# A change to a kernel

A Trainium2 kernel in raw Bass. Each change is traced through the code before it is run; then its result is given, and at the end why.

## The inputs

From the reference program:

~~~python
kernel_name = 'mk_sandwich_d1_jaxref_r8_ccd3b9'
~~~

The reference program's inputs, by name, type and shape:

~~~text
L0_attn_x: float32 [2, 1024, 128]
L0_attn_Wqkv: float32 [384, 128]
L0_attn_Wproj: float32 [128, 128]
L0_attn_bproj: float32 [128]
L0_ffn_Wqkv: float32 [6, 128, 3072]
L0_ffn_q_scale: float32 [6, 64]
L0_ffn_k_scale: float32 [6, 64]
L0_ffn_Wo: float32 [6, 1024, 128]
L0_ffn_ln_g: float32 [6, 128]
L0_ffn_ln_b: float32 [6, 128]
L0_ffn_W1: float32 [6, 128, 682]
L0_ffn_b1: float32 [6, 682]
L0_ffn_W2: float32 [6, 341, 128]
L0_ffn_b2: float32 [6, 128]
~~~

## The kernel

This version passes the check below. Parts that the changes do not touch are left out, as marked.

~~~python
from contextlib import ExitStack
import concourse.bass as bass
from concourse import mybir
F32 = mybir.dt.float32
BF16 = mybir.dt.bfloat16
I32 = mybir.dt.int32
ALU = mybir.AluOpType
ACT = mybir.ActivationFunctionType
AX = mybir.AxisListType
P = 128
B, N, D = 2, 1024, 128
T = B * N
GT = 512
NG = T // GT
NT = T // P
EPS = 1e-5
H1, D1 = 16, 8
QT = N // P
DEPTH, HEADS, DH, WIN = 6, 16, 64, 32
INNER = HEADS * DH
NC = INNER // P
F = 341
# ... lines 23 to 36 left out
SIDE_RING = 3
# ... lines 38 to 40 left out
        for kind, g in side_steps(s):
# ... lines 42 to 49 left out
SIDE_KINDS = ("xT", "mean0", "var0", "oT", "proj", "mean1", "var1", "mean2", "var2")
def first_attention(nc, c, x, wqkv, wproj, bproj, weights):
    with ExitStack() as ctx:
        sb = lambda n, s, d=F32: ctx.enter_context(nc.sbuf_tensor(n, s, d))
        sem = lambda n: ctx.enter_context(nc.semaphore(n))
        side = ctx.enter_context(nc.psum_tensor("side_ps", [P, SIDE_RING, GT], F32))
# ... lines 56 to 61 left out
        qkv = sb("qkv", [P, 4, 3, D1, H1])
        qk_prod = sb("qk_prod", [P, 2, D1, H1, H1])
        pv_prod = sb("pv_prod", [P, 2, H1, D1, H1])
        prob = sb("prob", [P, 2, H1, H1])
        nmax, den = sb("nmax", [P, 2, H1]), sb("den", [P, 2, H1])
        o_tok = sb("o_tok", [P, 2, TPG, D])
        x_loaded, w_loaded, const_loaded = sem("x_loaded"), sem("w_loaded"), sem("p_const_loaded")
        cleared, cast_ready, wT_filled, wT_ready = sem("p_cleared"), sem("cast_ready"), sem("wT_filled"), sem("wT_ready")
        filled = {kind: sem(f"p_{kind}_filled") for kind in SIDE_KINDS}
        drained = [sem(f"side{s}_drained") for s in range(SIDE_RING)]
        sq_ready, log_ready = sem("p_sq_ready"), sem("p_log_ready")
# ... lines 73 to 81 left out
        def slot(kind, g):
            return SIDE_PLACE[kind, g] % SIDE_RING
        def read(kind, g):
            return drained[slot(kind, g)], SIDE_PLACE[kind, g] // SIDE_RING + 1
        def unit(kind, g):
            return side[:, slot(kind, g), :]
        def norm_index(r, g):
            return norms.index((f"mean{r}", g))
        def cols(g):
            return slice(g * GT, (g + 1) * GT)
# ... lines 92 to 103 left out
        with nc.Block() as block:
            @block.sync
            def _(sp):
                for h in range(4):
                    sp.dma_start(xin[:, 4 * h:4 * h + 4, :], x_rows[:, 4 * h:4 * h + 4, :]).then_inc(x_loaded, 16)
# ... lines 109 to 114 stand in the diff
                weights.load_wo(sp, 0)
                weights.load_ffn(sp, 0)
# ... lines 117 to 123 stand in the diff
                pool.wait_ge(cleared, 1)
                nc.gpsimd.memset(c.eps[:], EPS).then_inc(cleared, 1)
                pool.wait_ge(cleared, 2)
                nc.gpsimd.memset(c.xsA[:], 0.0).then_inc(cleared, 1)
                pool.wait_ge(cleared, 3)
                def scale0(g):
                    pool.wait_ge(*read("var0", g))
                    if g >= 2:
                        pool.wait_ge(qkv_filled, TPG * (g - 1))
                    nc.gpsimd.tensor_tensor(xn[:, g % 2, :], xc[:, norm_index(0, g) % 3, :], sd[:, norm_index(0, g) % 3, :],
                                            ALU.mult).then_inc(xn_ready, 1)
# ... lines 135 to 174 left out
            def _(act):
# ... lines 176 to 244 left out
            def _(dve):
# ... lines 246 to 271 left out
                def values(t):
# ... lines 273 to 280 left out
                    nc.vector.tensor_reduce(den[:, t % 2, :], prob[:, t % 2, :, :], AX.X, ALU.add).then_inc(den_ready, 1)
                    dve.wait_ge(den_ready, t + 1)
                    nc.vector.reciprocal(den[:, t % 2, :], den[:, t % 2, :]).then_inc(rec_ready, 1)
                def outputs(t):
# ... lines 285 to 288 left out
                    nc.vector.tensor_reduce(num(t), pv_prod[:, t % 2, :, :, :], AX.X, ALU.add).then_inc(num_ready, 1)
                    dve.wait_ge(num_ready, t + 1)
                    dve.wait_ge(rec_ready, t + 1)
                    if t >= 2 * TPG:
                        dve.wait_ge(filled["oT"], t // TPG - 1)
                    nc.vector.tensor_tensor(o_tok[:, t // TPG % 2, t % TPG, :].rearrange("p (h d) -> p h d", h=H1), num(t),
                                            den[:, t % 2, :, None].broadcast_to([P, H1, D1]), ALU.mult).then_inc(o_ready, 1)
# ... lines 296 to 301 stand in the diff
                        scores(s)
                    if 0 <= s - 1 < NT:
                        soft(s - 1)
                    if 0 <= s - 2 < NT:
                        outputs(s - 2)
                    if 0 <= s - 1 < NT:
                        values(s - 1)
# ... lines 309 to 315 stand in the diff
                    k = SIDE_PLACE[kind, g]
                    if k >= SIDE_RING:
                        pe.wait_ge(drained[k % SIDE_RING], k // SIDE_RING)
                def project(t):
# ... lines 320 to 324 left out
                def mean(r, g):
                    if r == 0:
                        pe.wait_ge(*read("xT", g))
                    elif r == 1:
                        pe.wait_ge(*read("proj", g))
# ... lines 330 to 354 left out
                for s in range(STEPS):
# ... lines 356 to 369 left out
                    for kind, g in side_steps(s):
# ... lines 371 to 374 left out
                        elif kind == "oT":
# ... lines 376 to 379 left out
                            m.then_inc(filled["oT"], 1)
                        elif kind == "proj":
                            pe.wait_ge(*read("oT", g))
                            free("proj", g)
                            nc.tensor.matmul(unit("proj", g), wpT[:], oT[:, g % 2, :], start=True, stop=True).then_inc(filled["proj"], 1)
def shift_copy(nc, src, dst, g):
    col = xcol(g * GT)
# ... lines 387 to 417 stand in the diff
        eng.dma_start(self.w1[:], w1[layer]).then_inc(loaded, 16)
        for part in range(2):
            for i, (off, sz) in enumerate(FCH):
                src = b1[layer, part * F + off:part * F + off + sz].rearrange("(p q) -> p q", q=1)
                eng.dma_start(self.b1[0:sz, part, i:i + 1], src).then_inc(loaded, 16)
        for i, (off, sz) in enumerate(FCH):
            eng.dma_start(self.w2[0:sz, i, :], w2[layer, off:off + sz, :]).then_inc(loaded, 16)
LT = NT
# ... lines 426 to 438 stand in the diff
def pe_order():
    order = []
    for i in range(LAST):
        for kind in STEP:
            n = group_at(i, kind) if kind in ("W", "mean", "var", "h", "y") else tile_at(i, kind)
            if n is not None:
# ... lines 445 to 451 stand in the diff
        s = min(range(RING), key=lambda r: (free[r], r))
        where[kind, n] = (s, used[s])
# ... lines 454 to 460 stand in the diff
        sem = lambda n: ctx.enter_context(nc.semaphore(n))
# ... lines 462 to 469 stand in the diff
        nm, rs = sb("nmax_l", [P, 2, 2, NC]), sb("rsum", [P, 2, NC, 2])
        pT = sb("pT", [P, NC, P])
        oT = sb("oT_grp", [P, NC, GT])
# ... lines 473 to 484 stand in the diff
        xsF_ready, fsq_ready, fln_ready, rsd_ready, norm_ready, xn_ready, gelu_ready, xsA_ready = (sem(n) for n in (
            "xsF_ready", "f_sq_ready", "f_ln_ready", "f_rsd_ready", "f_norm_ready", "f_xn_ready", "gelu_ready", "xsA_ready"))
        def slot(kind, n):
            return WHERE[kind, n][0]
        def read(kind, n):
            return drained[slot(kind, n)], WHERE[kind, n][1] + 1
        def unit(kind, n):
            return ring[:, slot(kind, n), :]
        def tile_col(n):
# ... lines 494 to 499 stand in the diff
            @block.sync
            def _(sp):
                def move(n, dst, w, src, half, of):
                    sp.dma_start(vw[dst, n % 2, w, :, :], v[src, of % 2, half, :, :]).then_inc(windows_ready[n % 2], 16)
                def build_windows(n):
                    sp.wait_ge(*read("v", n))
                    if n >= 2:
                        sp.wait_ge(filled["O"], n - 1)
                    if n == 0:
                        sp.wait_ge(v_cleared, 1)
                    for half in range(2):
                        lo = 64 * half
                        move(n, slice(lo, lo + WIN), 0, slice(P - WIN, P), half, n + 1)
# ... lines 513 to 523 stand in the diff
                    if t == 2 and layer:
                        sp.wait_ge(filled["W"], layer * NG)
                        wt.load_wo(sp, layer)
                    if t == 5 and layer:
                        sp.wait_ge(*read("y", layer * NG - 1))
                        wt.load_ffn(sp, layer)
            @block.gpsimd
            def _(pool):
                def tables(layer):
# ... lines 533 to 560 stand in the diff
                nc.gpsimd.memset(v[P - WIN:, 1, :, :, :], 0.0).then_inc(v_cleared, 1)
                pool.wait_ge(v_cleared, 1)
                def each(body, n):
# ... lines 564 to 574 stand in the diff
            def _(act):
                def evacuate(kind, n, out, in_=None):
                    act.wait_ge(filled[kind], n + 1)
                    nc.scalar.activation(out, unit(kind, n) if in_ is None else in_, ACT.Copy).then_inc(drained[slot(kind, n)], 1)
# ... lines 579 to 598 stand in the diff
                        act.wait_ge(filled["S"], n)
                    else:
                        act.wait_ge(kT_cleared, 1)
                    act.wait_ge(filled["kT"], n + 1)
                    nc.scalar.activation(kT[:, :, n % 2, WIN:], src, ACT.Copy)
                    lead = src[:, :, P - WIN:] if (n + 1) % QT else c.xsA[:, None, 0:XPAD].broadcast_to([P, NC, WIN])
                    nc.scalar.activation(kT[:, :, (n + 1) % 2, 0:WIN], lead, ACT.Copy).then_inc(drained[slot("kT", n)], 1)
                def values(n):
                    if n >= 2:
                        act.wait_ge(filled["O"], n - 1)
                    if n >= 1:
# ... lines 610 to 616 stand in the diff
                        act.wait_ge(filled["O"], n)
                    evacuate("PT", n, pT[:].rearrange("p c t -> p (c t)"))
                def out_columns(n):
                    if n % TPG == 0 and n:
                        act.wait_ge(filled["W"], n // TPG)
                    evacuate("O", n, oT[:, :, (n % TPG) * P:(n % TPG + 1) * P],
                             unit("O", n).rearrange("p (c t) -> p c t", c=NC))
                def ffn_square(g):
                    act.wait_ge(*read("mean", g))
                    nc.scalar.activation(sd[:], xn[:], ACT.Square).then_inc(fsq_ready, 1)
                def ffn_rstd(g):
                    act.wait_ge(filled["var"], g + 1)
                    nc.scalar.activation(sd[:], unit("var", g)[:, 0:GT], ACT.Ln, bias=c.eps[:, 0:1]).then_inc(fln_ready, 1)
                    act.wait_ge(fln_ready, g + 1)
                    nc.scalar.activation(sd[:], sd[:], ACT.Exp, scale=-0.5).then_inc(drained[slot("var", g)], 1)
                def gelu(ch, g):
                    m, sz = g * len(FCH) + ch, FCH[ch][1]
                    act.wait_ge(filled[f"h{ch}"], g + 1)
                    act.wait_ge(wt.ffn_loaded, (g // NG + 1) * wt.FFN)
                    if m >= 2:
                        act.wait_ge(*read(f"h{(m - 2) % len(FCH)}", (m - 2) // len(FCH)))
                    nc.scalar.activation(gl[0:sz, m % 2, :], unit(f"h{ch}", g)[0:sz, 0:GT], ACT.Gelu,
                                         bias=wt.b1[0:sz, 1, ch:ch + 1]).then_inc(gelu_ready, 1)
# ... lines 640 to 643 left out
                def each(body, n):
                    if n is not None:
                        body(n)
                nc.scalar.preload_act_table_set("natural_log_exp_and_others")
                for i in range(LAST):
# ... lines 649 to 691 stand in the diff
                    dve.wait_ge(nm_ready, n + 1)
                    if n >= 2:
                        dve.wait_ge(filled["PT"], n - 1)
                        dve.wait_ge(rs_ready, n - 1)
                    nc.vector.tensor_tensor(prob[:, n % 2].rearrange("p c r k -> p r c k"), by_rc(unit("S", n)),
                                            nm[:, n % 2, :, :, None].broadcast_to([P, 2, NC, 2 * WIN]), ALU.add).then_inc(drained[slot("S", n)], 1)
                def sums(n):
# ... lines 699 to 701 left out
                    nc.vector.tensor_reduce(rs[:, n % 2], prob[:, n % 2], AX.X, ALU.add).then_inc(rs_ready, 1)
                    dve.wait_ge(rs_ready, n + 1)
                    nc.vector.reciprocal(rs[:, n % 2], rs[:, n % 2]).then_inc(rr_ready, 1)
                def add_attention(g):
                    cols = slice((g % NG) * GT, (g % NG + 1) * GT)
                    dve.wait_ge(filled["W"], g + 1)
                    nc.vector.tensor_tensor(c.xT[:, cols], unit("W", g)[:, 0:GT], c.xT[:, cols], ALU.add).then_inc(drained[slot("W", g)], 1)
# ... lines 709 to 715 left out
                    nc.vector.tensor_tensor(xn[:], c.xsF[:, col:col + GT], unit("mean", g)[:, 0:GT],
                                            ALU.subtract).then_inc(drained[slot("mean", g)], 1)
# ... lines 718 to 723 left out
                def gate(ch, g):
# ... lines 725 to 728 left out
                    nc.vector.scalar_tensor_tensor(hh[0:sz, ch, :], unit(f"h{ch}", g)[0:sz, GT:], wt.b1[0:sz, 0, ch:ch + 1],
                                                   gl[0:sz, m % 2, :], ALU.add, ALU.mult).then_inc(drained[slot(f"h{ch}", g)], 1)
                def add_ffn(g):
                    cols = slice((g % NG) * GT, (g % NG + 1) * GT)
                    dve.wait_ge(filled["y"], g + 1)
                    nc.vector.scalar_tensor_tensor(c.xT[:, cols], unit("y", g)[:, 0:GT], wt.b2[:, 0:1], c.xT[:, cols],
                                                   ALU.add, ALU.add).then_inc(drained[slot("y", g)], 1)
                    dve.wait_ge(*read("y", g))
                    if g < GROUPS - NG:
                        shift_copy(nc, c.xT, c.xsA, g % NG).then_inc(xsA_ready, 1)
                def gates(g):
                    for ch in range(len(FCH)):
                        gate(ch, g)
                def each(body, n):
# ... lines 743 to 753 stand in the diff
                    each(soft, tile_at(i, "S"))
                    each(gates, group_at(i, "h"))
            @block.tensor
            def _(pe):
                def window(n, j, r):
                    half = slice(64 * r, 64 * r + 64)
                    if j % 2 == 0:
                        return vw[half, n % 2, j // 2, :, :]
                    return v[half, n % 2, r, :, :] if j == 1 + 2 * r else vw[half, n % 2, 2, :, :]
                for kind, n in ORDER:
                    s, uses = WHERE[kind, n]
                    if uses:
# ... lines 766 to 780 stand in the diff
                            pe.wait_ge(wt.v_loaded[layer % 2], (layer // 2 + 1) * wt.V)
                        wv = wt.qkv[:, layer % 2, 2 * INNER:].rearrange("p (c r d) -> p r c d", r=2, c=NC)
# ... lines 783 to 793 stand in the diff
                            rows = first_tile if j == 0 else 0
                            for r in range(2):
                                half = slice(64 * r, 64 * r + 64)
# ... lines 797 to 803 stand in the diff
                                for j in range(WPT):
                                    m = nc.tensor.matmul(
                                        ps[32 * j:32 * j + 32, r * GT + ch * 64:r * GT + ch * 64 + 64],
                                        qT[64 * r:64 * r + 64, ch, 32 * j:32 * j + 32],
                                        kT[64 * r:64 * r + 64, ch, n % 2, 32 * j:32 * j + 64],
                                        start=False, stop=(ch == NC - 1), skip_group_check=True)
# ... lines 810 to 813 left out
                    elif kind == "O":
                        for part in ("PT", "v"):
                            pe.wait_ge(*read(part, n))
# ... lines 817 to 848 left out
def finish(nc, c, out):
    with ExitStack() as ctx:
        sb = lambda n, s, d=F32: ctx.enter_context(nc.sbuf_tensor(n, s, d))
        sem = lambda n: ctx.enter_context(nc.semaphore(n))
        ps = ctx.enter_context(nc.psum_tensor("fin_ps", [P, 8, GT], F32))
        xc, sd, z, rows = (sb(n, [P, T]) for n in ("e_xc", "e_sd", "e_z", "e_rows"))
        mean_filled, xc_ready, sq_ready, var_filled, log_ready, sd_ready = (sem(f"e_{n}") for n in (
            "mean_filled", "xc", "sq", "var_filled", "log", "sd"))
        y_ready, z_ready, zT_filled, rows_ready, stored = (sem(n) for n in ("y_ready", "z_ready", "zT_filled", "rows_ready", "out_stored"))
        with nc.Block() as block:
            @block.sync
            def _(sp):
# ... lines 861 to 866 left out
            def _(pe):
# ... lines 868 to 883 left out
            def _(act):
# ... lines 885 to 905 left out
            def _(pool):
                for g in range(NG):
                    pool.wait_ge(sd_ready, g + 1)
                    nc.gpsimd.tensor_tensor(grp(z)(g), grp(xc)(g), grp(sd)(g), ALU.mult).then_inc(y_ready, 1)
            @block.vector
            def _(dve):
                for g in range(NG):
                    dve.wait_ge(mean_filled, g + 1)
                    nc.vector.tensor_tensor(grp(xc)(g), grp(c.xT)(g), ps[:, g, :], ALU.subtract).then_inc(xc_ready, 1)
                for g in range(NG):
# ... lines 916 to 935 stand in the diff
def constants():
    import numpy as np
    f = np.float32
    half = np.arange(0, DH, 2, dtype=f)
    inv = (f(1.0) / np.power(f(10000.0), half / f(DH))).astype(f)
    t = np.arange(N, dtype=f)
    ang = (t[:, None] * inv[None, :]).astype(f)
    base = ((half + f(0.4 * DH)) / f(1.4 * DH)).astype(f)
    power = ((t - f(N // 2)) / f(WIN // 2)).astype(f)
# ... lines 945 to 957 stand in the diff
    import numpy as _np
    import concourse.bacc as _bacc
    from concourse import mybir as _mybir
# ... lines 961 to 968 stand in the diff
    args.append(nc.dram_tensor("out", (B, N, D), _mybir.dt.float32, kind="ExternalOutput").ap())
    program(nc, *args)
    r = _run(nc, [arrays], core_ids=[0])
    return r.results[0]["out"]
~~~

## The check

Each version is built for the chip and then run in the instruction-level simulator with its race detector on. The run must end, and the outputs must be finite and agree with the reference within bounds. A version can fail by a data race, a semaphore race, a deadlock, NaN or inf, wrong values, a read of memory that it has not written, or a refusal by the build. The simulator fills memory that was never written with NaN and refuses most reads of bytes that still belong to an earlier tile. The race detector takes semaphore waits and drains, with what follows from them, as order. Queue order serves between TensorE's matmuls and transposes, except in the row-tile case below; on another engine it does not order a compute instruction's write after an earlier compute instruction's read, whatever the distance. It also counts as data races, when nothing orders them, two engines on one PSUM bank and 32-partition quadrant, reads included; two matmuls from different row tiles of one tiling mode into one bank and quadrant; and two Pool instructions in which different Q7 cores both read or both write the same 16 partitions, the cores being counted from each operand's start partition. A wait on an engine's compute instruction covers its earlier compute instructions. Most reads of SBUF or PSUM bytes last written under another tensor's name are refused, padding included.

## Change 1, to the kernel above

~~~diff
--- before.py
+++ after.py
@@ -109,6 +109,8 @@
                 sp.dma_start(wp_in[:], wproj).then_inc(w_loaded, 16)
                 sp.dma_start(bp[:], bproj.rearrange("(p o) -> p o", o=1)).then_inc(w_loaded, 16)
                 sp.dma_start(c.rope[:], c.rope_dram).then_inc(const_loaded, 16)
+                sp.dma_start(c.ropeT[:], c.ropeT_dram).then_inc(const_loaded, 16)
+                sp.dma_start(c.qs[:], c.qs_dram).then_inc(const_loaded, 16)
                 weights.load_scales(sp, 0)
                 for part in range(3):
                     weights.load_qkv(sp, 0, part)
@@ -117,7 +119,7 @@
                 weights.load_scales(sp, 1)
                 for part in range(3):
                     weights.load_qkv(sp, 1, part)
-                sp.wait_ge(const_loaded, 16)
+                sp.wait_ge(const_loaded, 48)
             @block.gpsimd
             def _(pool):
                 nc.gpsimd.memset(c.ones_d[:], 1.0 / D).then_inc(cleared, 1)
@@ -296,6 +298,7 @@
                 dve.wait_ge(w_loaded, 80)
                 nc.vector.tensor_copy(c.identb[:], c.ident[:]).then_inc(cast_ready, 1)
                 nc.vector.tensor_copy(c.mask[:], c.mask32[:]).then_inc(cast_ready, 1)
+                nc.vector.tensor_reduce(c.quarters[:], c.ident[:].rearrange("p (h d) -> p h d", h=4), AX.X, ALU.add).then_inc(cast_ready, 1)
                 centre(0, 0)
                 for s in range(STEPS):
                     if s < NT:
@@ -309,7 +312,7 @@
                     for kind, g in side_steps(s):
                         if kind[:4] == "mean":
                             centre(int(kind[4]), g)
-                dve.wait_ge(cast_ready, 2)
+                dve.wait_ge(cast_ready, 3)
             @block.tensor
             def _(pe):
                 def free(kind, g):
@@ -387,31 +390,30 @@
     nc.vector.tensor_copy(dst[0:64, col:col + GT], src[0:64, g * GT:(g + 1) * GT])
     return nc.vector.tensor_copy(dst[64:P, col + 1:col + 1 + GT], src[64:P, g * GT:(g + 1) * GT])
 class Weights:
-    SCALES, QK, V, WO, FFN = 32, 32, 16, 64, 16 * 13
-    def __init__(self, nc, ctx, wqkv, qs, ks, wo, lg, lb, w1, b1, w2, b2):
+    SCALES, QK, V, WO, FFN = 16, 32, 16, 64, 16 * 13
+    def __init__(self, nc, ctx, wqkv, ks, wo, lg, lb, w1, b1, w2, b2):
         sb = lambda n, s, d=F32: ctx.enter_context(nc.sbuf_tensor(n, s, d))
-        self.dram = (wqkv, qs, ks, wo, lg, lb, w1, b1, w2, b2)
+        self.dram = (wqkv, ks, wo, lg, lb, w1, b1, w2, b2)
         self.qkv, self.wo = sb("w_qkv", [P, 2, 3 * INNER]), sb("w_o", [P, NC, D])
-        self.scales = sb("qk_scales", [P, 2, 2, DH])
+        self.scales = sb("k_scales", [P, 2, DH])
         self.lg, self.lb, self.b2 = sb("ln_g", [P, 1]), sb("ln_b", [P, 1]), sb("b2", [P, 1])
         self.w1, self.b1, self.w2 = sb("w1", [P, 2 * F]), sb("b1", [P, 2, len(FCH)]), sb("w2", [P, len(FCH), D])
         self.scales_loaded, self.qk_loaded, self.v_loaded = (
             [ctx.enter_context(nc.semaphore(f"{n}{b}")) for b in range(2)] for n in ("w_scales_loaded", "w_qk_loaded", "w_v_loaded"))
         self.wo_loaded, self.ffn_loaded = (ctx.enter_context(nc.semaphore(n)) for n in ("w_o_loaded", "w_ffn_loaded"))
     def load_scales(self, eng, layer):
-        for i, t in enumerate(self.dram[1:3]):
-            eng.dma_start(self.scales[:, layer % 2, i, :], t[layer:layer + 1, :].broadcast_to([P, DH])).then_inc(self.scales_loaded[layer % 2], 16)
+        eng.dma_start(self.scales[:, layer % 2, :], self.dram[1][layer:layer + 1, :].broadcast_to([P, DH])).then_inc(self.scales_loaded[layer % 2], 16)
     def load_qkv(self, eng, layer, part):
         cols = slice(part * INNER, (part + 1) * INNER)
         loaded = (self.v_loaded if part == 2 else self.qk_loaded)[layer % 2]
         eng.dma_start(self.qkv[:, layer % 2, cols], self.dram[0][layer, :, cols]).then_inc(loaded, 16)
     def load_wo(self, eng, layer):
-        src = self.dram[3][layer].rearrange("(m a r d) o -> a r d m o", a=2, r=2, d=DH)
+        src = self.dram[2][layer].rearrange("(m a r d) o -> a r d m o", a=2, r=2, d=DH)
         for a in range(2):
             for r in range(2):
                 eng.dma_start(self.wo[64 * a:64 * a + 64, 4 * r:4 * r + 4, :], src[a, r]).then_inc(self.wo_loaded, 16)
     def load_ffn(self, eng, layer):
-        lg, lb, w1, b1, w2, b2 = self.dram[4:]
+        lg, lb, w1, b1, w2, b2 = self.dram[3:]
         loaded = self.ffn_loaded
         for dst, src in ((self.lg, lg), (self.lb, lb), (self.b2, b2)):
             eng.dma_start(dst[:], src[layer].rearrange("(p q) -> p q", q=1)).then_inc(loaded, 16)
@@ -426,13 +428,15 @@
 TILES = DEPTH * LT
 GROUPS = DEPTH * NG
 RING = 4
-LATE = {"q": 0, "k": 0, "v": 1, "qT": 1, "kT": 1, "S": 1, "PT": 3, "O": 3, "W": 7, "mean": 8, "var": 8, "h": 9, "y": 10}
-STEP = ("q", "PT", "k", "qT", "W", "O", "kT", "mean", "y", "v", "var", "S", "h")
+LATE = {"q": 0, "k": 0, "v": 1, "qs": 1, "kT": 1, "S": 1, "PT": 3, "O": 3, "W": 7, "mean": 8, "var": 8, "h": 9, "y": 10}
+STEP = ("q", "PT", "k", "qs", "W", "O", "kT", "mean", "y", "v", "var", "S", "h")
 LAST = TILES + LATE["y"] + 1
 SS_SCALE = float(2 ** 20)
 def tile_at(i, kind):
     n = i - LATE[kind]
     return n if 0 <= n < TILES else None
+def norms_at(i):
+    return i if i <= TILES else None
 def group_at(i, kind):
     g, r = divmod(i - LATE[kind], TPG)
     return g if r == 0 and 0 <= g < GROUPS else None
@@ -445,7 +449,7 @@
                 order += [(f"h{ch}", n) for ch in range(len(FCH))] if kind == "h" else [(kind, n)]
     return order
 ORDER = pe_order()
-HOLD = {'q': 4, 'k': 3, 'S': 2, 'var': 2, 'kT': 1, 'mean': 1, 'h2': 2, 'qT': 1, 'h1': 2, 'PT': 1}
+HOLD = {'q': 4, 'k': 3, 'S': 2, 'var': 2, 'kT': 1, 'mean': 1, 'h2': 2, 'qs': 1, 'h1': 2, 'PT': 1}
 def assign_slots():
     free, used, where = [0] * RING, [0] * RING, {}
     for k, (kind, n) in enumerate(ORDER):
@@ -454,7 +458,7 @@
         free[s], used[s] = k + 1 + HOLD.get(kind, 1), used[s] + 1
     return where
 WHERE = assign_slots()
-KINDS = ("q", "k", "v", "qT", "kT", "S", "PT", "O", "W", "mean", "var", "h0", "h1", "h2", "y")
+KINDS = ("q", "k", "v", "qs", "kT", "S", "PT", "O", "W", "mean", "var", "h0", "h1", "h2", "y")
 def layers(nc, c, wt):
     with ExitStack() as ctx:
         sb = lambda n, s, d=F32: ctx.enter_context(nc.sbuf_tensor(n, s, d))
@@ -462,8 +466,9 @@
         ring = ctx.enter_context(nc.psum_tensor("ring", [P, RING, 2 * GT], F32))
         sqr = sb("squares", [P, 2, INNER])
         rot, rot2 = sb("rot", [P, 2, 2, INNER]), sb("rot2", [P, 2, INNER])
+        sqh = sb("square_sums", [P, NC // 2, P])
         ss, yv = sb("ss", [P, 2 * HEADS]), sb("rsqrt", [P, 2 * HEADS])
-        rope = sb("rope_layer", [P, 2, 2, 2, QT, DH])
+        rope = sb("rope_layer", [P, 2, 2, QT, DH])
         qT, kT = sb("qT", [P, NC, P]), sb("kT", [P, NC, 2, WIN + P])
         v, vw = sb("v_tok", [P, 2, 2, NC, DH]), sb("v_win", [P, 2, 3, NC, DH])
         prob = sb("l_prob", [P, 2, NC, 2, 2 * WIN])
@@ -473,12 +478,14 @@
         xn, sd = sb("f_xn", [P, GT]), sb("f_sd", [P, GT])
         gl, hh = sb("gelu", [P, 2, GT]), sb("hidden", [P, len(FCH), GT])
         kT_cleared, v_cleared = sem("kT_cleared"), sem("v_cleared")
+        q_moved = [sem(f"q_blocks{b}_moved") for b in range(2)]
+        sqh_ready, scaled_ready = sem("sqh_ready"), sem("prob_scaled")
         windows_ready = [sem(f"v_windows{b}_ready") for b in range(2)]
         filled = {kind: sem(f"{kind}_filled_l") for kind in KINDS}
         drained = [sem(f"slot{s}_drained") for s in range(RING)]
         rope_ready = sem("rope_ready")
-        sq_ready, t1_ready, rot_ready, unit_ready = (
-            [sem(f"{n}_{x}_ready") for x in "qk"] for n in ("sq", "t1", "rot", "unit"))
+        sq_ready, t1_ready, rot_ready = ([sem(f"{n}_{x}_ready") for x in "qk"] for n in ("sq", "t1", "rot"))
+        unit_ready, qs_negated = sem("unit_k_ready"), sem("qs_negated")
         ss_ready, clamp_ready, ln_done, rsqrt_ready = sem("ss_ready"), sem("clamp_ready"), sem("ss_ln_ready"), sem("rsqrt_ready")
         nm_ready, exp_ready, rs_ready, rr_ready, pn_ready = (sem(n) for n in (
             "nm_ready", "exp_ready", "rsum_ready", "rrec_ready", "pnorm_ready"))
@@ -494,6 +501,8 @@
             return xcol((n % LT) * P)
         def windows(n):
             return windows_ready[n % 2], 16 * 8 * (n // 2 + 1)
+        def moved(n):
+            return q_moved[n % 2], 16 * 8 * (n // 2 + 1)
         def by_rc(ap):
             return ap.rearrange("p (r c k) -> p r c k", r=2, c=NC)
         with nc.Block() as block:
@@ -513,11 +522,24 @@
                         move(n, slice(lo + WIN, lo + 64), 0, slice(0, WIN), half, n)
                         move(n, slice(lo, lo + 64), 1, slice(WIN, P - WIN), half, n)
                         move(n, slice(lo, lo + 64), 2, slice(64 - lo, P - lo), half, n)
+                def move_q(n):
+                    sp.wait_ge(rot_ready[0], n + 1)
+                    if n >= 1:
+                        sp.wait_ge(filled["S"], n)
+                    for b in range(2):
+                        for r in range(2):
+                            src = 64 * b + 32 * r
+                            for e in range(2):
+                                dst = 64 * r + 32 * e
+                                sp.dma_start(qT[dst:dst + 32, 4 * b:4 * b + 4, :],
+                                             rot[src:src + 32, 0, n % 2, e * GT:(e + 1) * GT].rearrange("p (c t) -> p c t", t=P)
+                                             ).then_inc(q_moved[n % 2], 16)
                 for n in range(TILES):
+                    move_q(n)
                     build_windows(n)
                     layer, t = divmod(n, LT)
                     if t == 0 and 1 <= layer < DEPTH - 1:
-                        sp.wait_ge(rope_ready, 6 * (layer + 1))
+                        sp.wait_ge(rope_ready, 3 * (layer + 1))
                         wt.load_scales(sp, layer + 1)
                         for part in range(3):
                             wt.load_qkv(sp, layer + 1, part)
@@ -533,28 +555,33 @@
                     pool.wait_ge(wt.scales_loaded[layer % 2], (layer // 2 + 1) * wt.SCALES)
                     if layer >= 2:
                         pool.wait_ge(*read("k", (layer - 1) * LT - 1))
-                    for x in range(2):
-                        nc.gpsimd.tensor_tensor(rope[:, layer % 2, x, 0, :, :], c.rope[:, :, 2 * x, :],
-                                                wt.scales[:, layer % 2, x, None, :].broadcast_to([P, QT, DH]), ALU.mult).then_inc(rope_ready, 1)
-                        for half in range(2):
-                            mine, other = slice(32 * half, 32 * half + 32), slice(32 - 32 * half, 64 - 32 * half)
-                            nc.gpsimd.tensor_tensor(rope[:, layer % 2, x, 1, :, mine], c.rope[:, :, 2 * x + 1, mine],
-                                                    wt.scales[:, layer % 2, x, None, other].broadcast_to([P, QT, DH // 2]),
-                                                    ALU.mult).then_inc(rope_ready, 1)
+                    nc.gpsimd.tensor_tensor(rope[:, layer % 2, 0, :, :], c.rope[:, :, 0, :],
+                                            wt.scales[:, layer % 2, None, :].broadcast_to([P, QT, DH]), ALU.mult).then_inc(rope_ready, 1)
+                    for half in range(2):
+                        mine, other = slice(32 * half, 32 * half + 32), slice(32 - 32 * half, 64 - 32 * half)
+                        nc.gpsimd.tensor_tensor(rope[:, layer % 2, 1, :, mine], c.rope[:, :, 1, mine],
+                                                wt.scales[:, layer % 2, None, other].broadcast_to([P, QT, DH // 2]),
+                                                ALU.mult).then_inc(rope_ready, 1)
                 def join(x, n):
                     pool.wait_ge(t1_ready[x], n + 1)
                     pool.wait_ge(*read("qk"[x], n))
                     nc.gpsimd.tensor_tensor(rot[:, x, n % 2, :], rot[:, x, n % 2, :], rot2[:, x, :], ALU.add).then_inc(rot_ready[x], 1)
-                def scale(x, n):
+                def scale_keys(n):
                     pool.wait_ge(rsqrt_ready, n + 1)
-                    pool.wait_ge(rot_ready[x], n + 1)
-                    hv = rot[:, x, n % 2, :].rearrange("p (h d) -> p h d", h=HEADS)
-                    nc.gpsimd.tensor_tensor(hv, hv, yv[:, x * HEADS:(x + 1) * HEADS, None].broadcast_to([P, HEADS, DH]),
-                                            ALU.mult).then_inc(unit_ready[x], 1)
+                    pool.wait_ge(rot_ready[1], n + 1)
+                    hv = rot[:, 1, n % 2, :].rearrange("p (h d) -> p h d", h=HEADS)
+                    nc.gpsimd.tensor_tensor(hv, hv, yv[:, HEADS:, None].broadcast_to([P, HEADS, DH]), ALU.mult).then_inc(unit_ready, 1)
+                def scale_scores(n):
+                    pool.wait_ge(rsqrt_ready, n + 2)
+                    pool.wait_ge(*read("S", n))
+                    nc.gpsimd.tensor_tensor(prob[:, n % 2], prob[:, n % 2],
+                                            yv[:, 0:HEADS].rearrange("p (c r) -> p c r", r=2)[:, :, :, None].broadcast_to([P, NC, 2, 2 * WIN]),
+                                            ALU.mult).then_inc(scaled_ready, 1)
                 def normalise(n):
                     pool.wait_ge(rr_ready, n + 1)
                     nc.gpsimd.tensor_tensor(prob[:, n % 2], prob[:, n % 2], rs[:, n % 2, :, :, None].broadcast_to([P, NC, 2, 2 * WIN]),
                                             ALU.mult).then_inc(pn_ready, 1)
+                nc.gpsimd.tensor_scalar(c.nqs[:], c.qs[:, :, 1], -1.0, None, ALU.mult).then_inc(qs_negated, 1)
                 tables(0)
                 nc.gpsimd.memset(kT[:], 0.0).then_inc(kT_cleared, 1)
                 pool.wait_ge(kT_cleared, 1)
@@ -564,11 +591,11 @@
                     if n is not None:
                         body(n)
                 for i in range(TILES + 3):
+                    each(scale_scores, tile_at(i - 1, "S"))
                     each(lambda n: join(0, n), tile_at(i, "q"))
                     each(lambda n: join(1, n), tile_at(i, "k"))
                     each(normalise, tile_at(i - 1, "S"))
-                    each(lambda n: scale(0, n), tile_at(i, "q"))
-                    each(lambda n: scale(1, n), tile_at(i, "k"))
+                    each(scale_keys, tile_at(i, "k"))
                     if i % LT == 7 and i // LT + 1 < DEPTH:
                         tables(i // LT + 1)
             @block.scalar
@@ -579,20 +606,17 @@
                 def square(x, n):
                     act.wait_ge(filled["qk"[x]], n + 1)
                     if n >= 1:
-                        act.wait_ge(ss_ready, 2 * (n - 1) + x + 1)
+                        act.wait_ge((sqh_ready, ss_ready)[x], n)
                     nc.scalar.activation(sqr[:, x, :], unit("qk"[x], n), ACT.Square).then_inc(sq_ready[x], 1)
                 def rsqrt(n):
                     act.wait_ge(clamp_ready, n + 1)
                     if n >= 1:
-                        act.wait_ge(unit_ready[0], n)
-                        act.wait_ge(unit_ready[1], n)
+                        act.wait_ge(unit_ready, n)
+                    if n >= 2:
+                        act.wait_ge(scaled_ready, n - 1)
                     nc.scalar.activation(yv[:], ss[:], ACT.Ln, scale=SS_SCALE).then_inc(ln_done, 1)
                     act.wait_ge(ln_done, n + 1)
                     nc.scalar.activation(yv[:], yv[:], ACT.Exp, scale=-0.5).then_inc(rsqrt_ready, 1)
-                def q_columns(n):
-                    if n >= 1:
-                        act.wait_ge(filled["S"], n)
-                    evacuate("qT", n, qT[:].rearrange("p c t -> p (c t)"))
                 def k_columns(n):
                     src = unit("kT", n).rearrange("p (c t) -> p c t", c=NC)
                     if n >= 1:
@@ -610,7 +634,7 @@
                         act.wait_ge(*windows(n - 1))
                     evacuate("v", n, v[:, n % 2, :, :, :].rearrange("p r c d -> p (r c d)"))
                 def exponentials(n):
-                    act.wait_ge(*read("S", n))
+                    act.wait_ge(scaled_ready, n + 1)
                     nc.scalar.activation(prob[:, n % 2], prob[:, n % 2], ACT.Exp, scale=8.0 * SS_SCALE).then_inc(exp_ready, 1)
                 def prob_columns(n):
                     if n >= 1:
@@ -649,43 +673,76 @@
                     each(lambda n: square(0, n), tile_at(i, "q"))
                     each(prob_columns, tile_at(i, "PT"))
                     each(lambda n: square(1, n), tile_at(i, "k"))
-                    each(q_columns, tile_at(i, "qT"))
                     each(exponentials, tile_at(i - 1, "S"))
                     each(out_columns, tile_at(i, "O"))
                     each(k_columns, tile_at(i, "kT"))
                     each(ffn_square, group_at(i, "mean"))
                     each(ffn_rstd, group_at(i, "var"))
                     each(values, tile_at(i, "v"))
-                    each(rsqrt, tile_at(i, "q"))
+                    each(rsqrt, norms_at(i))
                     each(gelus, group_at(i, "h"))
             @block.vector
             def _(dve):
-                def rotate(x, n):
+                def rotate_columns(n):
+                    def cols(ap):
+                        return ap.rearrange("p (c t) -> p c t", t=P)
+                    def table(w):
+                        return c.ropeT[:, w, None, (n % QT) * P:(n % QT + 1) * P].broadcast_to([P, NC // 2, P])
+                    layer, ps = n // LT, unit("q", n)
+                    half = [slice(e * GT, (e + 1) * GT) for e in range(2)]
+                    dve.wait_ge(sq_ready[0], n + 1)
+                    if n == 0:
+                        dve.wait_ge(qs_negated, 1)
+                    if n >= 2:
+                        dve.wait_ge(*moved(n - 2))
+                    for e in range(2):
+                        m = nc.vector.scalar_tensor_tensor(cols(rot[:, 0, n % 2, half[e]]), cols(ps[:, half[e]]),
+                                                           c.qs[:, layer, e:e + 1], table(0), ALU.mult, ALU.mult)
+                    m.then_inc(t1_ready[0], 1)
+                    if n >= 1:
+                        dve.wait_ge(rot_ready[0], n)
+                    for e in range(2):
+                        by = c.qs[:, layer, 0:1] if e else c.nqs[:, layer:layer + 1]
+                        m = nc.vector.scalar_tensor_tensor(cols(rot2[:, 0, half[e]]), cols(ps[:, half[1 - e]]), by, table(1),
+                                                           ALU.mult, ALU.mult)
+                    m.then_inc(drained[slot("q", n)], 1)
+                def rotate_rows(n):
                     def heads(ap):
                         return ap.rearrange("p (h e d) -> p h e d", h=HEADS, e=2)
                     def table(k):
-                        return rope[:, (n // LT) % 2, x, k, n % QT, :].rearrange(
+                        return rope[:, (n // LT) % 2, k, n % QT, :].rearrange(
                             "p (o e d) -> p o e d", o=1, e=2).broadcast_to([P, HEADS, 2, DH // 2])
-                    kind = "qk"[x]
-                    dve.wait_ge(sq_ready[x], n + 1)
-                    if n % LT == 0 and x == 0:
-                        dve.wait_ge(rope_ready, 6 * (n // LT + 1))
+                    dve.wait_ge(sq_ready[1], n + 1)
+                    if n % LT == 0:
+                        dve.wait_ge(rope_ready, 3 * (n // LT + 1))
                     if n >= 2:
-                        dve.wait_ge(filled["qT" if x == 0 else "kT"], n - 1)
-                    nc.vector.tensor_tensor(heads(rot[:, x, n % 2, :]), heads(unit(kind, n)), table(0), ALU.mult).then_inc(t1_ready[x], 1)
+                        dve.wait_ge(filled["kT"], n - 1)
+                    nc.vector.tensor_tensor(heads(rot[:, 1, n % 2, :]), heads(unit("k", n)), table(0), ALU.mult).then_inc(t1_ready[1], 1)
                     if n >= 1:
-                        dve.wait_ge(rot_ready[x], n)
-                    nc.vector.tensor_tensor(heads(rot2[:, x, :]), heads(unit(kind, n))[:, :, ::-1, :], table(1),
-                                            ALU.mult).then_inc(drained[slot(kind, n)], 1)
+                        dve.wait_ge(rot_ready[1], n)
+                    nc.vector.tensor_tensor(heads(rot2[:, 1, :]), heads(unit("k", n))[:, :, ::-1, :], table(1),
+                                            ALU.mult).then_inc(drained[slot("k", n)], 1)
+                def query_sums(n):
+                    dve.wait_ge(sq_ready[0], n + 1)
+                    if n >= 1:
+                        dve.wait_ge(filled["qs"], n)
+                    nc.vector.tensor_tensor(sqh[:].rearrange("p c t -> p (c t)"), sqr[:, 0, 0:GT], sqr[:, 0, GT:],
+                                            ALU.add).then_inc(sqh_ready, 1)
+                def query_lengths(n):
+                    dve.wait_ge(filled["qs"], n + 1)
+                    dve.wait_ge(ln_done, n + 1)
+                    nc.vector.tensor_scalar(ss[:, 0:HEADS].rearrange("p (b c r) -> p c b r", b=2, r=2),
+                                            unit("qs", n)[:, 0:HEADS].rearrange("p (c b r) -> p c b r", b=2, r=2),
+                                            1e-24, None, ALU.max).then_inc(drained[slot("qs", n)], 1)
                 def lengths(n):
                     if n >= 1:
                         dve.wait_ge(ln_done, n)
-                    for x in range(2):
-                        dve.wait_ge(sq_ready[x], n + 1)
-                        nc.vector.tensor_reduce(ss[:, x * HEADS:(x + 1) * HEADS], sqr[:, x, :].rearrange("p (h d) -> p h d", h=HEADS),
+                    if n < TILES:
+                        dve.wait_ge(sq_ready[1], n + 1)
+                        nc.vector.tensor_reduce(ss[:, HEADS:], sqr[:, 1, :].rearrange("p (h d) -> p h d", h=HEADS),
                                                 AX.X, ALU.add).then_inc(ss_ready, 1)
-                    dve.wait_ge(ss_ready, 2 * n + 2)
-                    nc.vector.tensor_scalar(ss[:], ss[:], 1e-24, None, ALU.max).then_inc(clamp_ready, 1)
+                        dve.wait_ge(ss_ready, n + 1)
+                    nc.vector.tensor_scalar(ss[:, HEADS:], ss[:, HEADS:], 1e-24, None, ALU.max).then_inc(clamp_ready, 1)
                 def soft(n):
                     dve.wait_ge(filled["S"], n + 1)
                     nc.vector.tensor_reduce(nm[:, n % 2], by_rc(unit("S", n)), AX.X, ALU.max, negate=True).then_inc(nm_ready, 1)
@@ -743,11 +800,13 @@
                     if n is not None:
                         body(n)
                 for i in range(LAST):
-                    each(lambda n: rotate(0, n), tile_at(i, "q"))
-                    each(lambda n: rotate(1, n), tile_at(i, "k"))
+                    each(rotate_columns, tile_at(i, "q"))
+                    each(query_sums, tile_at(i, "q"))
+                    each(query_lengths, tile_at(i, "qs"))
+                    each(rotate_rows, tile_at(i, "k"))
                     each(sums, tile_at(i - 1, "S"))
                     each(centre, group_at(i, "mean"))
-                    each(lengths, tile_at(i, "q"))
+                    each(lengths, norms_at(i))
                     each(add_attention, group_at(i, "W"))
                     each(add_ffn, group_at(i, "y"))
                     each(affine, group_at(i, "var"))
@@ -766,15 +825,23 @@
                         pe.wait_ge(drained[s], uses)
                     ps = unit(kind, n)
                     if kind in ("q", "k"):
-                        x, layer, t = "qk".index(kind), n // LT, n % LT
+                        layer, t = n // LT, n % LT
                         if kind == "q" and layer and t % TPG == 0:
                             pe.wait_ge(xsA_ready, (layer - 1) * NG + t // TPG + 1)
                         if t == 0:
                             pe.wait_ge(wt.qk_loaded[layer % 2], (layer // 2 + 1) * wt.QK)
-                        for h in range(2):
-                            f = x * INNER + h * GT
-                            m = nc.tensor.matmul(ps[:, h * GT:(h + 1) * GT], c.xsA[:, tile_col(n):tile_col(n) + P],
-                                                 wt.qkv[:, layer % 2, f:f + GT], start=True, stop=True)
+                        x_cols = c.xsA[:, tile_col(n):tile_col(n) + P]
+                        if kind == "q":
+                            wq = wt.qkv[:, layer % 2, 0:INNER].rearrange("p (b c r e d) -> p e c b r d", b=2, c=NC // 2, r=2, e=2)
+                            for e in range(2):
+                                for ch in range(NC // 2):
+                                    at = e * GT + ch * P
+                                    m = nc.tensor.matmul(ps[:, at:at + P], wq[:, e, ch, :, :, :], x_cols, start=True, stop=True)
+                        else:
+                            for h in range(2):
+                                f = INNER + h * GT
+                                m = nc.tensor.matmul(ps[:, h * GT:(h + 1) * GT], x_cols, wt.qkv[:, layer % 2, f:f + GT],
+                                                     start=True, stop=True)
                     elif kind == "v":
                         layer = n // LT
                         if n % LT == 0:
@@ -783,11 +850,14 @@
                         for r in range(2):
                             m = nc.tensor.matmul(ps[:, r * GT:(r + 1) * GT], c.xsA[:, tile_col(n):tile_col(n) + P], wv[:, r, :, :],
                                                  start=True, stop=True)
-                    elif kind in ("qT", "kT"):
-                        x = "qk".index(kind[0])
-                        pe.wait_ge(unit_ready[x], n + 1)
+                    elif kind == "qs":
+                        pe.wait_ge(sqh_ready, n + 1)
+                        for ch in range(NC // 2):
+                            m = nc.tensor.matmul(ps[:, 4 * ch:4 * ch + 4], sqh[:, ch, :], c.quarters[:], start=True, stop=True)
+                    elif kind == "kT":
+                        pe.wait_ge(unit_ready, n + 1)
                         for ch in range(NC):
-                            m = nc.tensor.transpose(ps[:, ch * P:(ch + 1) * P], rot[:, x, n % 2, ch * P:(ch + 1) * P], c.ident[:])
+                            m = nc.tensor.transpose(ps[:, ch * P:(ch + 1) * P], rot[:, 1, n % 2, ch * P:(ch + 1) * P], c.ident[:])
                     elif kind == "S":
                         first_tile = int(n % QT == 0)
                         for j in range(WPT):
@@ -797,7 +867,7 @@
                                 nc.tensor.matmul(ps[32 * j:32 * j + 32, r * GT:(r + 1) * GT], c.identb[half, 64 * r:64 * r + WIN],
                                                  c.mask[half, rows, None, :].broadcast_to([64, NC, 2 * WIN]),
                                                  start=True, stop=False, skip_group_check=True)
-                        pe.wait_ge(*read("qT", n))
+                        pe.wait_ge(*moved(n))
                         pe.wait_ge(*read("kT", n))
                         for ch in range(NC):
                             for r in range(2):
@@ -916,20 +986,22 @@
                     dve.wait_ge(y_ready, g + 1)
                     nc.vector.tensor_tensor(grp(z)(g), grp(z)(g), grp(c.x1)(g), ALU.add).then_inc(z_ready, 1)
 class Chip:
-    def __init__(self, nc, ctx, ident, rope, mask):
+    def __init__(self, nc, ctx, ident, rope, ropeT, mask, qs):
         sb = lambda n, s, d=F32: ctx.enter_context(nc.sbuf_tensor(n, s, d))
         self.ident_dram, self.rope_dram, self.mask_dram = ident, rope, mask
+        self.ropeT_dram, self.qs_dram = ropeT, qs
         self.ident, self.identb = sb("ident", [P, P]), sb("identb", [P, P], BF16)
         self.ones_d, self.eps = sb("ones_d", [P, P]), sb("eps", [P, 1])
         self.mask32, self.mask = sb("mask32", [P, 2, 2 * WIN]), sb("mask", [P, 2, 2 * WIN], BF16)
-        self.rope = sb("rope", [P, QT, 4, DH])
+        self.rope, self.ropeT = sb("rope", [P, QT, 2, DH]), sb("ropeT", [P, 2, N])
+        self.qs, self.nqs, self.quarters = sb("q_scales", [P, DEPTH, 2]), sb("q_scales_neg", [P, DEPTH]), sb("quarters", [P, 4])
         self.x0, self.xT = sb("x0", [P, T]), sb("xT", [P, T])
         self.x1 = self.x0
         self.xsA, self.xsF = sb("xsA", [P, B * XB]), sb("xsF", [P, B * XB])
-def program(nc, x, wqkv1, wproj, bproj, wqkv, qs, ks, wo, lg, lb, w1, b1, w2, b2, ident, rope, mask, out):
+def program(nc, x, wqkv1, wproj, bproj, wqkv, qs, ks, wo, lg, lb, w1, b1, w2, b2, ident, rope, ropeT, mask, out):
     with ExitStack() as ctx:
-        c = Chip(nc, ctx, ident, rope, mask)
-        wt = Weights(nc, ctx, wqkv, qs, ks, wo, lg, lb, w1, b1, w2, b2)
+        c = Chip(nc, ctx, ident, rope, ropeT, mask, qs)
+        wt = Weights(nc, ctx, wqkv, ks, wo, lg, lb, w1, b1, w2, b2)
         first_attention(nc, c, x, wqkv1, wproj, bproj, wt)
         layers(nc, c, wt)
         finish(nc, c, out)
@@ -945,13 +1017,13 @@
     scale = np.power(base[None, :], power[:, None]).astype(f)
     cos, sin = np.cos(ang).astype(f), np.sin(ang).astype(f)
     rec = (f(1.0) / scale).astype(f)
-    tab = np.stack([np.concatenate([a, b], -1) for a, b in (
-        (cos * scale, cos * scale), (-sin * scale, sin * scale), (cos * rec, cos * rec), (-sin * rec, sin * rec))], 1)
-    tab = np.ascontiguousarray(tab.reshape(QT, P, 4, DH).transpose(1, 0, 2, 3)).astype(f)
+    tab = np.stack([np.concatenate([a, b], -1) for a, b in ((cos * rec, cos * rec), (-sin * rec, sin * rec))], 1)
+    tabT = np.ascontiguousarray(np.tile(np.stack([(cos * scale).T, (sin * scale).T], 1), (4, 1, 1))).astype(f)
+    tab = np.ascontiguousarray(tab.reshape(QT, P, 2, DH).transpose(1, 0, 2, 3)).astype(f)
     i, j = np.arange(P)[:, None] % WIN, np.arange(2 * WIN)[None, :] - WIN
     ordinary = np.where((j > i) | (i > j + WIN), f(NEG), f(0))
     start = np.where(j < 0, f(NEG), ordinary)
-    return np.eye(P, dtype=f), tab, np.ascontiguousarray(np.stack([ordinary, start], 1)).astype(f)
+    return np.eye(P, dtype=f), tab, tabT, np.ascontiguousarray(np.stack([ordinary, start], 1)).astype(f)
 _INS = ["L0_attn_x", "L0_attn_Wqkv", "L0_attn_Wproj", "L0_attn_bproj", "L0_ffn_Wqkv", "L0_ffn_q_scale", "L0_ffn_k_scale",
         "L0_ffn_Wo", "L0_ffn_ln_g", "L0_ffn_ln_b", "L0_ffn_W1", "L0_ffn_b1", "L0_ffn_W2", "L0_ffn_b2"]
 def kernel(**inputs):
@@ -961,8 +1033,10 @@
     from concourse.bass_utils import run_bass_kernel_spmd as _run
     nc = _bacc.Bacc("TRN2", target_bir_lowering=False, num_devices=1)
     arrays, args = {}, []
-    ident, rope, mask = constants()
-    for name, a in [(n, inputs[n]) for n in _INS] + [("ident", ident), ("rope", rope), ("mask", mask)]:
+    ident, rope, ropeT, mask = constants()
+    given = dict(inputs)
+    given["L0_ffn_q_scale"] = _np.tile(_np.asarray(inputs["L0_ffn_q_scale"]).reshape(DEPTH, 2, DH // 2).transpose(2, 0, 1), (4, 1, 1))
+    for name, a in [(n, given[n]) for n in _INS] + [("ident", ident), ("rope", rope), ("ropeT", ropeT), ("mask", mask)]:
         a = _np.ascontiguousarray(a)
         arrays[f"in_{name}"] = a
         args.append(nc.dram_tensor(f"in_{name}", a.shape, _mybir.dt.from_np(a.dtype), kind="ExternalInput").ap())
~~~

### Trace

1. Hunks in order.
 - SP loads of `ropeT` and `qs` are added; the closing wait on `const_loaded` goes from 16 to 48.
 - DVE gains a reduce into `c.quarters`; `cast_ready` goes to 3.
 - `Weights` drops `qs`; `scales` becomes [P, 2, 64], SCALES 16; the `dram` indices move.
 - The "qT" kind becomes "qs"; `norms_at` is new; `HOLD` and `KINDS` are renamed to match.
 - `layers` gains `sqh`, halves `rope`, and adds `q_moved`, `scaled_ready`, `qs_negated` and `moved`.
 - SP gains `move_q`. Pool gains `scale_scores` and `nqs`, and loses query scaling.
 - ACT: the waits of `square` and `rsqrt` change, `q_columns` goes, `exponentials` waits on `scaled_ready`.
 - DVE: `rotate` splits in two; `query_sums` and `query_lengths` are new; `lengths` covers keys only.
 - PE: q is computed in columns; "qs" uses `sqh` and `quarters`.
 - Chip, program, constants and host arrays follow.

2. Constant loads. `rope`, `ropeT` and `qs` each add 16, so 48 is the full total. The wait closes SP's part of the first block, and later users are in `layers`. The host `qs` is 32 x 6 x 2 tiled four times, giving [128, 6, 2]; `tabT` is [32, 2, 1024] tiled to [128, 2, 1024]. Both match their tensors.

3. `quarters`: `c.ident` viewed as [P, 4, 32], reduced over X, gives [P, 4] with a one in column p // 32. It follows the same `w_loaded` 80 wait as the identity copy. Three increments meet the wait for 3.

4. `Weights` indices. The tuple is now (wqkv, ks, wo, lg, ...): index 1 is ks, 2 is wo, and 3 onward is lg. One load per layer agrees with SCALES = 16. `tables` makes three increments per layer, matching `3 * (layer + 1)`.

5. Query matmul. `wq` splits 1024 as b 2, c 4, r 2, e 2, d 32. The stationary holds b, r, d = 128 columns; the output lands at `e * 512 + ch * 128`, four per bank, disjoint and with no accumulation across them. Partition 64b + 32r + d then agrees with `c.qs`, and `move_q` sends block (b, r, e) to `dst = 64r + 32e`, chunks 4b to 4b+3. Eight DMAs of 16 make the 128 per tile in `moved`. `move_q(n)` waits for `rot_ready[0]` and for S(n-1), the last reader of `qT`. This place is sound.

6. `rotate_columns`: half 0 takes `x0*qs0*cos`, then `x1*nqs*sin` with nqs = -qs1; half 1 takes `x1*qs1*cos` and `x0*qs0*sin`. That is the rotation. `nqs` is covered by `dve.wait_ge(qs_negated, 1)`. Reuse of `rot[:, 0, n % 2]` waits `moved(n - 2)`, and reuse of `rot2` waits `rot_ready[0]`. At most one tensor input of each operation is in PSUM.

7. Does the delayed scaling stay ordered? `scale_scores(n)` waits `rsqrt_ready` n + 2, so `rsqrt(n+1)`, whose query half belongs to tile n. `rsqrt(n)` overwrites that half after `scaled_ready` n - 1, so after tile n - 2, the previous owner. Keys are covered by `unit_ready` n. In trip i, ACT runs `exponentials(i-2)` before `rsqrt(i)`, but that needs only `rsqrt(i-1)`, issued one trip earlier. No cycle appears here.

8. Query sums of squares. `sqh` = first half plus second half of the squares; "qs" gives column 4c + 2b + r per token; `query_lengths` writes `ss` at 8b + 2c + r, the head order. The value scaled later uses the (c r) view of 16, also head order. In layout this closes.

9. Who writes `ss` before its first reader? Trip i = 0 on DVE: `query_lengths` is called with `tile_at(0, "qs")`; LATE is 1, so n = -1 and the result is None: skipped. Then `lengths(0)` runs: `tensor_reduce(ss[:, HEADS:], ...)` writes columns 16 to 31, then `tensor_scalar(ss[:, HEADS:], ss[:, HEADS:], ...)` clamps those same columns and raises `clamp_ready` to 1. Columns 0 to 15 are untouched.

10. ACT in trip 0: `each(rsqrt, norms_at(i))` gives `rsqrt(0)`. It waits `clamp_ready` 1, then issues `nc.scalar.activation(yv[:], ss[:], ACT.Ln, scale=SS_SCALE)`. That reads all 32 columns of `ss`. The first write of columns 0 to 15 is `query_lengths(0)` in trip 1, which itself waits `ln_done` 1, the increment of that very Ln. So the read precedes the write on every schedule.

11. Could an initial fill close this? The old `lengths` wrote both halves through `for x in range(2)`, and the diff removes that half. The added lines contain no memset of `ss`; the printed Pool preamble fills `kT` and `v` only. The unchanged code had no need for a fill.

12. What do the bytes hold? `layers` takes its SBUF after `first_attention` has released its own. Before `ss` stand `sqr` 8192, `rot` 16384, `rot2` 8192 and `sqh` 2048 bytes, so about 34 KiB in. The first stage's printed `qkv`, `qk_prod`, `pv_prod`, `prob` and `o_tok` alone take about 46 KiB, so `ss` most likely lies over its bytes, under another name. Otherwise the bytes are unwritten and NaN-filled. The check refuses the former.

13. Other trips. In a middle trip n, `query_lengths(n-1)` precedes the clamp on DVE, so `clamp_ready` covers its write. In the last, n = TILES = 96, the key reduce is skipped and the clamp acts on columns already written; `query_lengths(95)` has run. Only the first trip is uncovered.

14. Space: in `layers`, `rope_layer` falls by 8192 bytes while `sqh` adds 2048, and Chip and Weights together add under 4 KiB. No build refusal shows in the printed operands.

15. Weighing. The query layout, moves and waits hold up. The certain fault is the first `rsqrt`, which reads `ss[:, 0:HEADS]` ahead of any write to it. It is met on the first tile, before any output. The forecast is a refused read of bytes not written under that name; NaN on the way is the next most likely form.

Verdict before the run: it reads memory that it has not written, or goes out of bounds (chance of passing: 4 in 100).

### Result

The version was refused by the build.

~~~text
AssertionError: matmul: the stationary operand (lhsT) lowers to [[6144, 128], [512, 2], [64, 2], [1, 32]], which must be a [K, M] pattern with exactly one free dimension (got 4 dims including the partition dim); slice or rearrange lhsT so its free dims merge (the compiler back end: "RHS AP can only have one free dimension")
  line 1044, in kernel: program(nc, *args)
  line 1006, in program: layers(nc, c, wt)
  line 815, in layers: @block.tensor
  line 839, in _: m = nc.tensor.matmul(ps[:, at:at + P], wq[:, e, ch, :, :, :], x_cols, start=True, stop=True)
~~~

## Trying a fix

The build refuses the query matmul. `wq[:, e, ch, :, :, :]` leaves b, r and d, and the message gives them as [512, 2], [64, 2], [1, 32] after the partition entry [6144, 128]: three free dimensions where lhsT may have one. With e and ch fixed, 128 columns are picked in runs of 32 and no steps merge. Change 1 made the weights stationary; step 5 passed the order but not this form. The repair here lays those 128 columns side by side. Permuting them in the host array, where `q_scale` is already reordered, keeps every load, count and matmul number. The other printed stationary operands, such as `sqh[:, ch, :]`, have one free dimension. The fault of steps 9 to 11 was hidden behind the refusal, so `rsqrt(0)` is confined to the key half.

~~~diff
--- before.py
+++ after.py
@@ -615,7 +615,8 @@
                     if n >= 2:
                         act.wait_ge(scaled_ready, n - 1)
-                    nc.scalar.activation(yv[:], ss[:], ACT.Ln, scale=SS_SCALE).then_inc(ln_done, 1)
+                    mine = slice(0 if n else HEADS, 2 * HEADS)
+                    nc.scalar.activation(yv[:, mine], ss[:, mine], ACT.Ln, scale=SS_SCALE).then_inc(ln_done, 1)
                     act.wait_ge(ln_done, n + 1)
-                    nc.scalar.activation(yv[:], yv[:], ACT.Exp, scale=-0.5).then_inc(rsqrt_ready, 1)
+                    nc.scalar.activation(yv[:, mine], yv[:, mine], ACT.Exp, scale=-0.5).then_inc(rsqrt_ready, 1)
                 def k_columns(n):
                     src = unit("kT", n).rearrange("p (c t) -> p c t", c=NC)
@@ -833,9 +834,8 @@
                         x_cols = c.xsA[:, tile_col(n):tile_col(n) + P]
                         if kind == "q":
-                            wq = wt.qkv[:, layer % 2, 0:INNER].rearrange("p (b c r e d) -> p e c b r d", b=2, c=NC // 2, r=2, e=2)
                             for e in range(2):
                                 for ch in range(NC // 2):
                                     at = e * GT + ch * P
-                                    m = nc.tensor.matmul(ps[:, at:at + P], wq[:, e, ch, :, :, :], x_cols, start=True, stop=True)
+                                    m = nc.tensor.matmul(ps[:, at:at + P], wt.qkv[:, layer % 2, at:at + P], x_cols, start=True, stop=True)
                         else:
                             for h in range(2):
@@ -1036,4 +1036,8 @@
     ident, rope, ropeT, mask = constants()
     given = dict(inputs)
+    wqkv = _np.array(inputs["L0_ffn_Wqkv"])
+    wq = wqkv[:, :, 0:INNER].reshape(DEPTH, D, 2, NC // 2, 2, 2, DH // 2)
+    wqkv[:, :, 0:INNER] = wq.transpose(0, 1, 5, 3, 2, 4, 6).reshape(DEPTH, D, INNER)
+    given["L0_ffn_Wqkv"] = wqkv
     given["L0_ffn_q_scale"] = _np.tile(_np.asarray(inputs["L0_ffn_q_scale"]).reshape(DEPTH, 2, DH // 2).transpose(2, 0, 1), (4, 1, 1))
     for name, a in [(n, given[n]) for n in _INS] + [("ident", ident), ("rope", rope), ("ropeT", ropeT), ("mask", mask)]:
~~~

Column `e * GT + ch * P` now starts 128 adjacent columns in b, r, d order, so lhsT has one free dimension and partitions still match `c.qs`. `rsqrt(0)` reads only written columns; `scale_keys(0)` needs only those, and `scale_scores(0)` waits for `rsqrt(1)`. No count or tensor size changes. The remaining risks are a further refused access pattern, the space total, or the unprinted `NEG`, whose masked scores now carry a different scale. These leave the pass likely but not certain. Chance of passing: 76 in 100.

The patched version passed the check.

The run confirms that the reordered slice builds, that query order and scales still agree, and that outputs stay within bounds; the patched version was not run on a chip. The patch cures the fault. It moves a reordering of the query weights to the host, and `rsqrt(0)` no longer fills the query half of `yv`, which `scale_scores(0)` takes only after `rsqrt(1)`. That second part was not run alone, so its need is unproven.

## Why change 1 failed

The rule is the build's: outside the DoubleRow modes, a matmul's stationary operand is a [K, M] pattern with exactly one free dimension. Neighbouring dimensions merge only when the outer step equals the inner step times the inner count, and here e lies between r and d, and c between b and r.

Before the change the queries used the token slice `c.xsA[:, tile_col(n):tile_col(n) + P]` as stationary operand, one run of 128 columns, and the weights only as moving operand.

On a chip. The build refuses this version, so no program exists and nothing reaches a chip.

The trace in hindsight. Step 5 went wrong. It said "The stationary holds b, r, d = 128 columns" and closed with "This place is sound." It counted columns and checked their order, but never asked whether three dimensions make a legal stationary operand. The swap of roles between tokens and weights called for a fresh check of that operand. Step 14, "No build refusal shows in the printed operands", repeats the miss.

Steps 9 to 11 read the code correctly: the first Ln reads columns 0 to 15 of `ss` before any write. The patched version leaves those columns out of `rsqrt(0)`, in agreement with them, but no run shows that read failing. A build refusal comes before any simulator read, so step 15 was wrong to rank that read first. Its second form, NaN, would not have reached the outputs by this path: `rsqrt(1)` rewrites the query half of `yv` before `scale_scores(0)` reads it. Step 12 also miscounts: with four tiles in a group, the five tensors it names come to 44 KiB, not about 46, which still exceeds the 34 KiB before `ss`.

To carry over. When a change makes a rearranged view the stationary operand of a matmul outside the DoubleRow modes, multiply out its strides and check that everything after the partition merges into one free dimension; a correct column count and order do not show that.
